# A change to a kernel

A Trainium2 kernel in raw Bass. Each change is traced through the code before it is run; then its result is given, and at the end why.

## The inputs

From the reference program:

~~~python
kernel_name = 'mk_decoder_preln_d1_seqx_r8_5bb291'
~~~

The reference program's inputs, by name, type and shape:

~~~text
x: float32 [8, 256, 128]
ctx_1024: float32 [8, 256, 128]
L0_attn_norm_w: float32 [128]
L0_attn_Wq: float32 [128, 1024]
L0_attn_Wkv: float32 [128, 2048]
L0_attn_Wout: float32 [1024, 128]
L0_attn_Wg: float32 [128, 16]
L0_ffn_Wg: float32 [128, 12]
L0_ffn_Wup: float32 [12, 128, 512]
L0_ffn_bup: float32 [12, 512]
L0_ffn_Wdown: float32 [12, 512, 128]
L0_ffn_bdown: float32 [12, 128]
~~~

## The kernel

This version passes the check below. Parts that the changes do not touch are left out, as marked.

~~~python
from contextlib import ExitStack
import numpy as np
import concourse.bass as bass
from concourse import mybir
F32 = mybir.dt.float32
F32R = mybir.dt.float32r
BF16 = mybir.dt.bfloat16
I32 = mybir.dt.int32
ALU = mybir.AluOpType
ACT = mybir.ActivationFunctionType
AX = mybir.AxisListType
P = 128
B, S, D = 8, 256, 128
T = S // P
NT = B * T
H, DH = 16, 64
PAIRS = H // 2
BLOCKS = 3
RH, RD = 16, 8
HALF = RH * RD * RD // 2
E, HID, TOPK = 12, 512, 3
HC = HID // P
N = B * S
SLOTS = 256
HALVES = SLOTS // P
TILES = (N * TOPK + E * (SLOTS - 1)) // SLOTS
EARLY = -(-((B - 2) * S * TOPK - E * (SLOTS - 1)) // SLOTS)
LATE = TILES - EARLY
DEPTH = 6
ROUNDS = -(-LATE // DEPTH)
CAP = N + SLOTS
PAD = S + SLOTS
ROWS = E * CAP + SLOTS
ROW = D + 2
SKIP = 1 << 20
FOUT = 4
SCALE = DH ** -0.5
# ... lines 38 to 44 left out
def retention_tables():
# ... lines 46 to 55 left out
    for s, g in ((scale, decay), (1.0 / scale, 1.0 / decay)):
        for f, w in ((np.cos(angle), np.ones(RD)), (np.sin(angle), sign)):
            t = np.repeat(f.astype(np.float64) * s, 2, axis=1) * w
            out.append((g[:, :, None] * t[:, None, :]).reshape(S, RH * RD))
    return np.stack(out).reshape(4, T, P, D).transpose(2, 0, 1, 3).astype(np.float32).copy()
def bc(ap, dim, n):
    shape = list(ap.shape)
    return ap.unsqueeze(dim).broadcast_to(shape[:dim] + [n] + shape[dim:])
def decoder(nc, x, ctx, norm_w, wq, wkv, wout, wg, f_wg, f_wup, f_bup, f_wdown, f_bdown, tables, out):
    with ExitStack() as stack:
        def sb(name, shape, dt=F32):
            return stack.enter_context(nc.sbuf_tensor(name, shape, dt))
        def bank(name):
            return stack.enter_context(nc.psum_tensor(name, [P, 512], F32))
        def sem(name):
            return stack.enter_context(nc.semaphore(name))
        x_all = sb("x_all", [P, NT, D])
        wq_sb = sb("wq_sb", [P, H * DH])
        wkv_sb = sb("wkv_sb", [P, 2 * H * DH])
        wout_sb = sb("wout_sb", [P, PAIRS, D])
        wg_sb = sb("wg_sb", [P, H])
        fwg_sb = sb("fwg_sb", [P, E])
        normw_sb = sb("normw_sb", [P, 1])
# ... lines 79 to 88 stand in the diff
        xN_hi = sb("xN_hi", [P, S], F32R)
        xN_lo = sb("xN_lo", [P, S], F32R)
        qk = sb("qk", [P, 2, S])
        ident = sb("ident", [P, P])
        ident16 = sb("ident16", [P, P], BF16)
        mask16 = sb("mask16", [P, 2, P], BF16)
        tri = sb("tri", [P, P])
        ones = sb("ones", [P, P])
        tri_r = sb("tri_r", [P, P], F32R)
        ones_r = sb("ones_r", [P, P], F32R)
        st6 = sb("st6", [P, NT, 6])
        mv = sb("mv", [P, NT, 2])
        rs1 = sb("rs1", [P, NT])
        ms = sb("ms", [P, NT])
        nwt = sb("nwt", [P, NT])
        nwa = sb("nwa", [P, NT])
        nwy = sb("nwy", [P, NT])
        xrn = sb("xrn", [P, T, D])
        gexp = sb("gexp", [P, T, H])
        gate1 = sb("gate1", [P, T, H])
        gate = sb("gate", [P, T, H])
        v_sb = sb("v_sb", [P, T, H, DH])
        nmx = sb("nmx", [P, 2, 2, 2])
# ... lines 112 to 117 left out
        x1b = sb("x1b", [P, T, D])
        x2b = sb("x2b", [P, T, D])
# ... lines 120 to 123 left out
        xn2 = sb("xn2", [P, T, D])
        xc3 = sb("xc3", [P, T, D])
        xn3 = sb("xn3", [P, T, D])
        xn3T = sb("xn3T", [P, S])
        ctx_b = sb("ctx_b", [P, T, D])
        kq1 = sb("kq1", [P, T, D])
        kq2 = sb("kq2", [P, T, D])
        kt = sb("kt", [P, T, D])
        qt = sb("qt", [P, T, D])
        kv = sb("kv", [P, T, 2, HALF])
        sum4 = sb("sum4", [P, HALF // RD, 4])
        sum2 = sb("sum2", [P, HALF // RD, 2])
        prod = sb("prod", [P, 2, HALF])
        ret = sb("ret", [P, T, D])
# ... lines 138 to 156 left out
        same = sb("same", [P, T, TOPK, E])
        samew = sb("samew", [P, T, TOPK, E])
        slot_i = sb("slot_i", [P, T, TOPK], I32)
        result_row = sb("result_row", [P, T, TOPK], I32)
        packed = sb("packed", [P, T, TOPK, ROW])
        padding = sb("padding", [P, PAD // P, ROW])
        count = sb("count", [P, E])
        steps256 = sb("steps256", [P, N // SLOTS])
        more = sb("more", [P, E, N // SLOTS])
        tiles_of = sb("tiles_of", [P, E])
        upto = sb("upto", [P, E, E])
        uptot = sb("uptot", [P, E, E])
        ends = sb("ends", [P, E])
        tau = sb("tau", [P, ROUNDS * DEPTH])
        real = sb("real", [P, ROUNDS * DEPTH])
        held = sb("held", [P, DEPTH])
        landed = sb("landed", [P, DEPTH], I32)
        past = sb("past", [P, LATE, E])
        moved = sb("moved", [P, LATE, E])
        eid = sb("eid", [P, LATE])
        rows = sb("rows", [P, LATE])
        whole = sb("whole", [P, E])
        begun = sb("begun", [P, E])
        ahead = sb("ahead", [P, E])
        used = sb("used", [P, E])
        base = sb("base", [P, E + 1])
        jump = sb("jump", [P, E])
        tau256 = sb("tau256", [P, LATE])
# ... lines 185 to 205 stand in the diff
        kv_last = wkv_sb[:, :].rearrange("p (t a n) -> p t a n", t=T, a=2)
        spare = sb("spare", [P, 1])
        spare_p = sb("spare_p", [P, 3 + T * TOPK])
        sc = stack.enter_context(nc.psum_tensor("sc", [P, 3, 512], F32))
        zb = bank("zb")
        tb = [bank("tb_a"), bank("tb_b")]
        ob = bank("ob")
        xb = bank("xb")
        ffn_up = [[sc[:, 0, :], sc[:, 2, :]], tb]
        ffn_T = sc[:, 1, :]
        def state_bank(b, half):
            return ob if b == B - 1 and half else xb
        def ffn_out(n):
            return ob if n > 1 and n % 2 == 0 else zb
        FIRST, OTHERS = slice(0, P), slice(P, H * DH)
        LAST_CHAIN = 3
        def score_bank(w, h):
# ... lines 223 to 232 stand in the diff
        consts_v = sem("consts_v")
        tables_ready = sem("tables_ready")
        pe_bup, a_bup, a_wqk = sem("pe_bup"), sem("a_bup"), sem("a_wqk")
        stat1 = sem("stat1")
        pe_S, pe_T, pe_PV, pe_Z, pe_XT, pe_G, pe_V, pe_OUT, pe_RET, pe_XN, pe_LG = (
            sem(n) for n in ("pe_S", "pe_T", "pe_PV", "pe_Z", "pe_XT", "pe_G", "pe_V", "pe_OUT",
                             "pe_RET", "pe_XN", "pe_LG"))
        v_nm, v_split, v_xlo, v_rg, v_norm, v_V, v_x1, v_x2, v_xn2, v_ret, v_xc3, v_xn3, v_lg, v_dl, v_xrn, v_chain = (
            sem(n) for n in ("v_nm", "v_split", "v_xlo", "v_rg", "v_norm", "v_V", "v_x1", "v_x2", "v_xn2", "v_ret", "v_xc3", "v_xn3",
                             "v_lg", "v_dl", "v_xrn", "v_chain"))
        a_P, a_PA, a_qk, a_hi_wv, a_PT, a_V, a_xT, a_xN, a_ge, a_xn3T, a_el = (
            sem(n) for n in ("a_P", "a_PA", "a_qk", "a_hi_wv", "a_PT", "a_V", "a_xT", "a_xN", "a_ge", "a_xn3T", "a_el"))
        a_kv, v_kv = sem("a_kv"), sem("v_kv")
        p_kv, p_q, p_sum, p_ret, p_pack, p_keep, p_cell, p_chain = (
            sem(n) for n in ("p_kv", "p_q", "p_sum", "p_ret", "p_pack", "p_keep", "p_cell", "p_chain"))
        pe_CNT, v_hit, v_filled, v_slot, v_pad, v_first, v_plan, v_fin = (sem(n) for n in ("pe_CNT", "v_hit", "v_filled", "v_slot", "v_pad", "v_first", "v_plan", "v_fin"))
        f_row = sem("f_row")
        f_T, f_hi, f_w, f_xg, f_up, f_gelu, f_dn, f_y, f_out = (
            sem(n) for n in ("f_T", "f_hi", "f_w", "f_xg", "f_up", "f_gelu", "f_dn", "f_y", "f_out"))
        xs = nc.dram_tensor("tokens_by_expert", (ROWS, ROW), F32, kind="Internal").ap()
        ys = nc.dram_tensor("results_by_token", (TOPK * N, D), F32, kind="Internal").ap()
        def at(b, per, k):
            if isinstance(b, tuple):
# ... lines 256 to 259 left out
                eng.wait_ge(s, value)
        def back(b):
            return (b[0], b[1] - 1) if isinstance(b, tuple) else b - 1
        def after(b):
            return (b[0], b[1] + 1) if isinstance(b, tuple) else b + 1
        def tile_of(b, t):
            return (b[0] * T + (b[1] * T + t)) if isinstance(b, tuple) else b * T + t
        def lagged(cur, prev, s, lag):
            b = cur if s >= lag else prev
            if b is None:
                return None
            return b, (s - lag) % PAIRS
        block = stack.enter_context(nc.Block())
        @block.sync
        def _(sp):
            x_v = x.rearrange("b (t p) d -> p (b t) d", p=P)
            sp.dma_start(x_all[:, 0:T, :], x_v[:, 0:T, :]).then_inc(ld_x, 16)
            sp.dma_start(wkv_sb[:, 0:H * DH], wkv[:, 0:H * DH]).then_inc(ld_wk, 16)
            sp.dma_start(wkv_sb[:, H * DH:], wkv[:, H * DH:]).then_inc(ld_wv, 16)
            sp.dma_start(x_all[:, T:NT, :], x_v[:, T:NT, :]).then_inc(ld_xs, 16)
            sp.dma_start(tab[:, :, :, :], tables).then_inc(ld_tab, 16)
            sp.dma_start(ctx_b[:, :, :], ctx[0].rearrange("(t p) d -> p t d", p=P)).then_inc(ld_ctx, 16)
            sp.dma_start(wout_sb[:, :, :], wout.rearrange("(c p) d -> p c d", p=P)).then_inc(ld_wo, 16)
# ... lines 283 to 308 stand in the diff
            sp.wait_ge(v_pad, 1)
            with sp.Fori(0, E) as i:
                r = sp.value_load(pad_row[0:1, bass.ds(i, 1)], min_val=0, max_val=E * CAP - PAD)
                sp.dma_start(xs[bass.ds(r, PAD), :].rearrange("(a p) w -> p a w", p=P), padding[:, :, :]).then_inc(padded, 16)
            for n in range(DEPTH, EARLY):
                load(n, first_plan, n)
            sp.wait_ge(v_plan, 1)
            for n in range(EARLY, TILES):
                load(n, plan, n - EARLY)
            sp.wait_ge(v_plan, 2)
            reached = [sp.value_load(landed[0:1, j:j + 1], min_val=HALVES * 16,
                                     max_val=len(range((EARLY + j) % DEPTH, TILES, DEPTH)) * HALVES * 16) for j in range(DEPTH)]
            for j in range(DEPTH):
                sp.wait_ge(scattered[(EARLY + j) % DEPTH], reached[j])
            y_v = ys.rearrange("(k n p) d -> p k n d", k=TOPK, p=P)
            for c in range(NT // FOUT):
                for k in range(TOPK):
                    n = slice(c * FOUT, (c + 1) * FOUT)
                    sp.dma_start(y3[c][:, k, :, :], y_v[:, k, n, :]).then_inc(ld_y[c], 16)
            out_v = out.rearrange("b (t p) d -> p (b t) d", p=P)
            for c in range(NT // FOUT):
                n = slice(c * FOUT, (c + 1) * FOUT)
                sp.wait_ge(f_out, c + 1)
                sp.dma_start(out_v[:, n, :], x_all[:, n, :]).then_inc(stored, 16)
            sp.wait_ge(stored, 16 * (NT // FOUT))
            for u in range(DEPTH):
                sp.wait_ge(scattered[u], len(range(u, TILES, DEPTH)) * HALVES * 16)
        @block.gpsimd
        def _(pool):
# ... lines 338 to 356 left out
            pool.iota(steps256[:, :], [[SLOTS, N // SLOTS]], base=0, channel_multiplier=0, **exact).then_inc(tables_ready, 1)
            pool.iota(tau256[:, :], [[SLOTS, LATE]], base=0, channel_multiplier=0, **exact).then_inc(tables_ready, 1)
            pool.iota(tau[:, :], [[1, ROUNDS * DEPTH]], base=0, channel_multiplier=0, **exact).then_inc(tables_ready, 1)
            pool.iota(result_row[:, :, :], [[P, T], [N, TOPK]], base=0, channel_multiplier=1).then_inc(tables_ready, 1)
            pool.memset(padding[:, :, 0:D], 0.0)
            pool.memset(padding[:, :, D + 1:ROW], 0.0).then_inc(tables_ready, 1)
            pool.iota(padding[:, :, D:D + 1].bitcast(I32), [[0, PAD // P], [0, 1]], base=SKIP, channel_multiplier=0).then_inc(tables_ready, 1)
# ... lines 364 to 366 left out
            pool.dma_start(xs[E * CAP:ROWS, :].rearrange("(a p) w -> p a w", p=P), padding[:, 0:SLOTS // P, :]).then_inc(dispatched, 16)
            pool.memset(spare_p[:, :], 0.0).then_inc(p_cell, 1)
            pool.wait_ge(ld_tab, 16)
# ... lines 370 to 372 left out
            def rotate(b, link0, src, dst, which):
# ... lines 374 to 381 left out
                return pool.tensor_tensor(dst[:, :, :], kq1[:, :, :], kq2[:, :, :], ALU.add)
            def keys(b, at_b, link0):
                pool.wait_ge(ld_ctx, at(b, 16, 16))
# ... lines 385 to 396 left out
            def retained(b, t):
                for half in range(2):
# ... lines 399 to 402 left out
                    pool.tensor_tensor(q4, pr[:, :, 0:4], pr[:, :, 4:8], ALU.add).then_inc(p_sum, 1)
                    pool.wait_ge(p_sum, at(b, 8, n + 1))
                    pool.tensor_tensor(q2, q4[:, :, 0:2], q4[:, :, 2:4], ALU.add).then_inc(p_sum, 1)
                    pool.wait_ge(p_sum, at(b, 8, n + 2))
                    pool.tensor_tensor(ret[:, t, half * 64:(half + 1) * 64], q2[:, :, 0], q2[:, :, 1], ALU.add).then_inc(p_ret, 1)
# ... lines 408 to 414 left out
            def pack(b):
                pool.wait_ge(v_xn3, at(b, 1, 1))
                wait(pool, dispatched, at(b, 16 * T * TOPK, 16))
                carry(0)
                for t in range(T):
                    ins = pool.tensor_copy(packed[:, t, :, 0:D], bc(xn3[:, t, :], 1, TOPK))
                ins.then_inc(p_pack, 1)
            def send(b, n):
                t, k = divmod(n, TOPK)
                pool.indirect_dma_start(
                    out=xs, out_offset=bass.IndirectOffsetOnAxis(ap=slot_i[:, t, k:k + 1], axis=0),
# ... lines 426 to 432 left out
            def dispatch(b):
                begin(b)
                for n in range(T * TOPK):
                    send(b, n)
            def keep(b):
                pool.wait_ge(v_x2, at(b, 1, 1))
                carry(2)
                pool.tensor_copy(x_all[:, bass.ds(tile_of(b, 0), T), :], x2b[:, :, :]).then_inc(p_keep, 1)
# ... lines 441 to 476 left out
            def scatter(n):
# ... lines 478 to 481 left out
                for a in range(HALVES):
                    pool.indirect_dma_start(
                        out=ys, out_offset=bass.IndirectOffsetOnAxis(ap=row_i[:, u, a:a + 1], axis=0),
                        in_=y_sb[:, u, a, :], in_offset=None,
                        bounds_check=TOPK * N - 1, oob_is_err=False).then_inc(scattered[u], 16)
# ... lines 487 to 502 left out
        def _(act):
            act.dma_start(wq_sb[:, :], wq).then_inc(ld_wq, 16)
            act.dma_start(normw_sb[:, :], norm_w.rearrange("(p a) -> p a", a=1)).then_inc(ld_n, 16)
            act.dma_start(wg_sb[:, :], wg).then_inc(ld_g, 16)
            def high_q(c):
                act.activation(wqk_hi[:, 0, c], wq_sb[:, c], ACT.Copy, scale=SCALE).then_inc(a_wqk, 1)
            def high_k(c):
                act.activation(wqk_hi[:, 1, c], wkv_sb[:, c], ACT.Copy).then_inc(a_wqk, 1)
            def xT_out(b):
                act.wait_ge(pe_XT, at(b, 1, 1))
                act.activation(xN[:, :], zb[:, S:2 * S], ACT.Copy, scale=normw_sb[:, 0:1])
                act.activation(xN_hi[:, :], zb[:, S:2 * S], ACT.Copy, scale=normw_sb[:, 0:1]).then_inc(a_xN, 1)
            def next_x(b):
                act.wait_ge(v_xlo, at(b, 1, 1))
                if b != 0:
                    act.wait_ge(pe_Z, at(back(b), PAIRS, PAIRS))
                act.activation(xT_hi[:, :], xN_hi[:, :], ACT.Copy)
                act.activation(xT_lo[:, :], xN_lo[:, :], ACT.Copy).then_inc(a_xT, 1)
            def qk_out(b, s):
                act.wait_ge(pe_Z, at(b, PAIRS, s + 1))
                act.activation(qk[:, :, :].rearrange("p h j -> p (h j)"), zb[:, :], ACT.Copy).then_inc(a_qk, 1)
            def probs(b, s):
                act.wait_ge(v_nm, at(b, PAIRS, s + 1))
                w = s % 2
                for h in (1, 0):
                    k, n = score_bank(w, h), score_place(w, h)
                    act.activation(p_sb[:, w, h, 0:P], sc[:, k, S:S + P], ACT.Exp, bias=nmx[:, w, 0, n:n + 1],
                                   accum_out=total[:, w, 0, h:h + 1])
                    act.activation(p_sb[:, w, h, P:3 * P], sc[:, k, 0:S], ACT.Exp, bias=nmx[:, w, 1, n:n + 1],
                                   accum_out=total[:, w, 1, h:h + 1]).then_inc(a_PA if h else a_P, 1)
            def pT_out(b, s):
                act.wait_ge(pe_T, at(b, PAIRS, s + 1))
                wait(act, v_norm, at(b, PAIRS, s - 1))
                for h in range(2):
                    ins = act.activation(pT[:, s % 2, h, :], tb[h][:, :], ACT.Copy)
                ins.then_inc(a_PT, 1)
            def v_out(b, n, src, t, half):
                act.wait_ge(pe_V, at(b, 4, n))
                act.activation(v_sb[:, t, half * 8:half * 8 + 8, 0:DH], src[:, :].rearrange("p (h d) -> p h d", h=8), ACT.Copy).then_inc(a_V, 1)
            def kv_high(b, t):
                act.wait_ge(p_kv, at(b, T, t + 1))
                act.activation(kv_hi[:, t, :, :], kv[:, t, :, :], ACT.Copy).then_inc(a_kv, 1)
            def step(cur, prev, nxt, s):
# ... lines 546 to 554 left out
                if prev is not None and s == 7:
                    act.wait_ge(pe_XN, at(prev, 1, 1))
                    act.activation(xn3T[:, :], xb[:, 0:S], ACT.Copy).then_inc(a_xn3T, 1)
                if cur is not None:
                    if s == 7 and nxt is not None:
                        next_x(nxt)
                    if s == 0:
                        act.wait_ge(pe_G, at(cur, 1, 1))
                        act.activation(gexp[:, :, :].rearrange("p t h -> p (t h)"), xb[:, 32:32 + T * H], ACT.Exp, scale=-1.0).then_inc(a_ge, 1)
# ... lines 564 to 576 left out
            act.wait_ge(ld_wq, 16)
            high_q(FIRST)
            act.wait_ge(ld_wk, 16)
            high_k(FIRST)
            act.wait_ge(ld_n, 16)
            xT_out(0)
            high_q(OTHERS)
            high_k(OTHERS)
            qk_out(0, 0)
            next_x(0)
            act.wait_ge(ld_wv, 16)
            act.activation(wv_hi[:, :], wkv_sb[:, H * DH:], ACT.Copy).then_inc(a_hi_wv, 1)
            for s in range(PAIRS):
                if s == 4:
                    act.wait_ge(pe_bup, 1)
                    act.activation(bup_sb[:, :, :].rearrange("p e c -> p (e c)"), xb[:, 0:E * HC], ACT.Copy).then_inc(a_bup, 1)
                    act.wait_ge(consts, 5)
                    act.wait_ge(consts_v, 1)
                    act.activation(tri_r[:, :], tri[:, :], ACT.Copy)
                    act.activation(ones_r[:, :], ones[:, :], ACT.Copy)
                step(0, None, 1, s)
            with act.Fori(0, B - 2) as i:
                for s in range(PAIRS):
# ... lines 600 to 621 stand in the diff
            def tile(n):
                if n + 1 < TILES:
# ... lines 624 to 630 stand in the diff
            for n in range(LAST_CHAIN):
                tile(n)
            act.wait_ge(pe_XN, B)
            act.activation(xn3T[:, :], xb[:, 0:S], ACT.Copy).then_inc(a_xn3T, 1)
            act.wait_ge(v_dl, B)
            act.activation(el[:, :, :], dl[:, :, :], ACT.Exp).then_inc(a_el, 1)
            for n in range(LAST_CHAIN, TILES):
                tile(n)
        @block.tensor
        def _(pe):
            pe.wait_ge(consts, 1)
            def x_T(b):
                pe.wait_ge(v_xrn, at(b, 1, 1))
                for t in range(T):
                    ins = pe.transpose(zb[:, S + t * P:S + (t + 1) * P], xrn[:, t, :], ident[:, :])
                ins.then_inc(pe_XT, 1)
            def split_product(o, lhs, rhs, last):
                for n, (l, m) in enumerate(((0, 0), (0, 1), (1, 0))):
                    ins = pe.matmul(o, lhs[l], rhs[m], start=(n == 0), stop=(last and n == 2), skip_group_check=True)
                return ins
            def qk_of(b, s, nxt):
                if s == 0:
                    pe.wait_ge(v_xlo, at(b, 1, 1))
# ... lines 654 to 663 left out
                for n in range(2):
                    ins = split_product(zb[:, n * S:(n + 1) * S], (wqk_hi[:, n, c], wqk_lo[:, n, c]),
                                        (xT_hi[:, :], xT_lo[:, :]) if s else (xN_hi[:, :], xN_lo[:, :]), True)
                ins.then_inc(pe_Z, 1)
            def scores(b, s):
# ... lines 669 to 673 left out
                for h in range(2):
                    if h:
                        wait(pe, a_PA, at(b, PAIRS, s))
                    pe.matmul(sc[:, score_bank(w, h), P:P + S].rearrange("p (a j) -> p a j", a=2), ident16[:, :],
                              mask16[:, :, :], start=True, stop=False, skip_group_check=True)
                pe.wait_ge(a_qk, at(b, PAIRS, s + 1))
                for t, o, n in ((1, 0, S), (0, S, P)):
                    for h in range(2):
                        r = slice(h * DH, (h + 1) * DH)
                        ins = pe.matmul(sc[:, score_bank(w, h), o:o + n], qk[r, 0, t * P:(t + 1) * P], qk[r, 1, 0:n],
                                        start=False, stop=(t == 0), skip_group_check=True)
# ... lines 685 to 700 left out
            def weigh(b, s):
# ... lines 702 to 706 left out
                for t in range(T):
                    for h in range(2):
                        ins = pe.matmul(ob[h * DH:(h + 1) * DH, t * P:S], v_sb[:, t, 2 * s + h, :],
                                        pT[:, s % 2, h, t * S:(2 + t) * P], start=(t == 0), stop=(t == 1), skip_group_check=True)
                ins.then_inc(pe_PV, 1)
            def expert_biases():
                pe.wait_ge(ld_wo, 48)
                pe.wait_ge(a_V, 1)
                pe.transpose(xb[:, 0:E * HC], bup_rows[:, :], ident[0:E * HC, 0:E * HC]).then_inc(pe_bup, 1)
            def gates(b, older):
                if older is not None:
                    pe.wait_ge(v_lg, at(older, 1, 1))
                else:
                    pe.wait_ge(ld_g, 16)
                for t in range(T):
                    ins = pe.matmul(xb[:, 32 + t * H:32 + (t + 1) * H], xN[:, t * P:(t + 1) * P], wg_sb[:, :], start=True, stop=True)
                ins.then_inc(pe_G, 1)
            def values(b, prev):
                if b == 0:
                    pe.wait_ge(v_split, 5)
                plan = ((zb, 1, 1), (xb, 0, 0), (tb[0], 0, 1), (tb[1], 1, 0))
                for n, (dst, t, half) in enumerate(plan):
# ... lines 729 to 737 left out
                    split_product(dst[:, :], (xT_hi[:, c], xT_lo[:, c]), (wv_hi[:, k], wv_lo[:, k]), True).then_inc(pe_V, 1)
            def project(cur, b, pairs):
# ... lines 740 to 745 left out
                for s in pairs:
                    for t in range(T):
                        ins = pe.matmul(xb[:, t * P:(t + 1) * P], oT[:, s, t, :], wout_sb[:, s, :],
                                        start=(t == 0 and s == 0), stop=(s == PAIRS - 1), skip_group_check=True)
                return ins
            def state(b, t, half):
# ... lines 752 to 768 left out
                parts = [(tri_r, m, t) for m in (kv_hi, kv_lo)] + [(ones_r, m, 0) for m in (kv_hi, kv_lo) if t]
# ... lines 770 to 817 left out
                    x_T(nxt)
                if cur is not None:
                    if s == 1:
                        values(cur, prev)
                if prev is None and s == 3:
                    expert_biases()
                if prev is not None:
                    if s in (4, 5):
                        state(prev, s - 4, 1)
                if older is not None:
                    counts(cur, older)
            def batch(cur, prev, nxt):
                for s in range(1, PAIRS):
                    step(cur, prev, nxt, None, s)
                step(nxt, cur, None, prev, 0)
            x_T(0)
            qk_of(0, 0, None)
            step(0, None, 1, None, 0)
            batch(0, None, 1)
            with pe.Fori(0, B - 2) as i:
                batch((i, 1), (i, 0), (i, 2))
            for s in range(1, PAIRS):
# ... lines 840 to 846 stand in the diff
                ins.then_inc(f_T, 1)
            def up(n):
                pe.wait_ge(f_xg, n + 1)
                wait(pe, f_gelu, 2 * (n - 1))
                for k in range(HC):
                    c = slice(k * P, (k + 1) * P)
                    ins = split_product(ffn_up[n % 2][k // 2][:, (k % 2) * SLOTS:(k % 2 + 1) * SLOTS],
                                        (wup_hi[:, n % 2, c], wup_lo[:, n % 2, c]),
                                        (xgT_hi[:, n % 2, :], xgT_lo[:, n % 2, :]), True)
# ... lines 856 to 871 stand in the diff
            weigh(b, PAIRS - 2)
            counts(None, b - 1)
            weigh(b, PAIRS - 1)
            turn_tokens(1)
            project(None, b, range(PAIRS)).then_inc(pe_OUT, 1)
            up(0)
            state(b, 0, 0)
            state(b, 0, 1)
            turn_tokens(2)
            down(0)
            up(1)
            state(b, 1, 0)
            state(b, 1, 1)
            turn_tokens(3)
            down(1)
            up(2)
            ffn_in(b)
            logits(b)
            down(2)
            counts(None, b)
            for n in range(LAST_CHAIN, TILES):
                if n + 1 < TILES:
# ... lines 894 to 899 left out
        def _(dve):
# ... lines 901 to 903 left out
            dve.memset(pick[:, :, TOPK:MAX8], NEG).then_inc(consts_v, 1)
# ... lines 905 to 907 left out
            def rsqrt(link, out_, val, n):
                y, a, t = nwy[:, 0:n], nwa[:, 0:n], nwt[:, 0:n]
                link(dve.tensor_single_scalar(t.bitcast(I32), val.bitcast(I32), 1, ALU.logical_shift_right))
                link(dve.tensor_scalar(y.bitcast(I32), t.bitcast(I32), -1.0, MAGIC, ALU.mult, ALU.add))
                for k in range(3):
                    link(dve.scalar_tensor_tensor(a, y, -0.5, y, ALU.mult, ALU.mult))
                    link(dve.scalar_tensor_tensor(t, a, 1.0, val, ALU.mult, ALU.mult))
                    link(dve.scalar_tensor_tensor(y if k < 2 else out_, t, 1.5, y, ALU.add, ALU.mult))
# ... lines 916 to 928 left out
            def first_scale(a, z):
                link1(dve.tensor_scalar(ms[:, a:z], mv[:, a:z, 1], 1.0 + RMS_EPS, LN_EPS * RMS_EPS, ALU.mult, ALU.add))
                rsqrt(link1, rs1[:, a:z], ms[:, a:z], z - a)
            dve.wait_ge(ld_x, 16)
# ... lines 933 to 945 left out
            def norm_in(b):
                wait(dve, pe_XT, at(b, 1, 0))
                for t in range(T):
                    n = tile_of(b, t)
                    ins = dve.tensor_scalar(xrn[:, t, :], x_all[:, bass.ds(n, 1), :].rearrange("p a d -> p (a d)"),
                                            mv[:, bass.ds(n, 1), 0], rs1[:, bass.ds(n, 1)], ALU.subtract, ALU.mult)
# ... lines 952 to 957 left out
            def x_low(b):
                dve.wait_ge(a_xN, at(b, 1, 1))
                dve.tensor_tensor(xN_lo[:, :], xN[:, :], xN_hi[:, :], ALU.subtract).then_inc(v_xlo, 1)
            def ratio(b, s, link):
                if s == 0:
                    dve.wait_ge(a_ge, at(b, 1, 1))
                    link(dve.tensor_scalar(gate1[:, :, :], gexp[:, :, :], 1.0, None, ALU.add))
# ... lines 965 to 967 left out
                dve.tensor_tensor(rg[:, s % 2, :, :].rearrange("p t (h d) -> p t h d", h=2), bc(rr[:, :, :], 3, DH),
                                  bc(gate[:, :, 2 * s:2 * s + 2], 3, DH), ALU.mult).then_inc(v_rg, 1)
# ... lines 970 to 973 left out
            def v_out(b, n, src, t, half):
                dve.wait_ge(pe_V, at(b, 4, n))
                dve.tensor_copy(v_sb[:, t, half * 8:half * 8 + 8, 0:DH], src[:, :].rearrange("p (h d) -> p h d", h=8)).then_inc(v_V, 1)
            def centre(link, src, dst):
# ... lines 978 to 983 left out
                for t in range(T):
                    ins = dve.tensor_scalar(dst[:, t, :], src[:, t, :], bmv[:, t, 0:1], None, ALU.subtract)
                return ins
            def deviation(link, dst):
                link(dve.tensor_scalar(dst[:, :], bmv[:, :, 1], LN_EPS, None, ALU.add))
                rsqrt(link, dst[:, :], dst[:, :], T)
            def first_residual(b, link):
                dve.wait_ge(pe_OUT, at(b, 1, 1))
                ins = dve.tensor_tensor(x1b[:, :, :], x_all[:, bass.ds(tile_of(b, 0), T), :],
                                        xb[:, 0:S].rearrange("p (t d) -> p t d", t=T), ALU.add)
# ... lines 994 to 996 left out
            def kv_low(b, t):
                dve.wait_ge(a_kv, at(b, T, t + 1))
                dve.tensor_tensor(kv_lo[:, t, :, :], kv[:, t, :, :], kv_hi[:, t, :, :], ALU.subtract).then_inc(v_kv, 1)
# ... lines 1000 to 1010 left out
            def add_state(t, half, link):
                link(dve.tensor_reduce(ret[:, t, half * 64:(half + 1) * 64], prod[:, half, :].rearrange("p (n d) -> p n d", d=RD), AX.X, ALU.add))
            def second_residual(b, link):
                dve.wait_ge(p_ret, at(b, 4, 4 if b != B - 1 else 2))
                for t in range(T):
                    ins = dve.scalar_tensor_tensor(x2b[:, t, :], ret[:, t, :], brs[:, t:t + 1], x1b[:, t, :], ALU.mult, ALU.add)
# ... lines 1017 to 1023 left out
            def route_a(b, link):
# ... lines 1025 to 1032 left out
                dve.tensor_tensor(dl[:, :, :], lg[:, :, 0:E], bc(top[:, :, 0], 2, E), ALU.subtract).then_inc(v_dl, 1)
            def choose(link):
                link(dve.tensor_copy(pick[:, :, 0:TOPK], top[:, :, 0:TOPK]), carry=True)
# ... lines 1036 to 1040 left out
            def route_b(b, link):
                dve.wait_ge(pe_CNT, at(b, 1, 1))
                link(dve.tensor_tensor(place[:, :, :], xb[:, 64:64 + T * E].rearrange("p (t e) -> p t e", t=T),
                                       bc(filled[:, :], 1, T), ALU.add))
                dve.tensor_tensor(slot1[:, :, :], place[:, :, :], hit[:, :, :], ALU.mult)
                dve.tensor_tensor(filled[:, :], filled[:, :], xb[:, 64 + T * E:64 + 3 * E], ALU.add).then_inc(v_filled, 1)
                dve.wait_ge(a_el, at(b, 1, 1))
                link(dve.tensor_tensor(hw[:, :, :], hit[:, :, :], el[:, :, :], ALU.mult))
                link(dve.tensor_reduce(es[:, :], hw[:, :, :], AX.X, ALU.add))
                link(dve.reciprocal(er[:, :], es[:, :]))
                dve.tensor_tensor(cwb[:, :, :], hw[:, :, :], bc(er[:, :], 2, E), ALU.mult)
            def route_c(b, link):
# ... lines 1053 to 1056 left out
                wait(dve, dispatched, at(b, 16 * T * TOPK, 16))
                link(ins)
                dve.tensor_scalar(slot_i[:, :, :], last3[:, :, 0:TOPK], -1.0, None, ALU.add)
                link(dve.tensor_tensor(same[:, :, :, :], bc(slot1[:, :, :], 2, TOPK), bc(last3[:, :, 0:TOPK], 3, E), ALU.is_equal))
                dve.tensor_copy(packed[:, :, :, D].bitcast(I32), result_row[:, :, :])
                link(dve.tensor_tensor(samew[:, :, :, :], same[:, :, :, :], bc(cwb[:, :, :], 2, TOPK), ALU.mult))
                dve.tensor_reduce(packed[:, :, :, D + 1], samew[:, :, :, :], AX.X, ALU.add).then_inc(v_slot, 1)
                link(dve.tensor_scalar(result_row[:, :, :], result_row[:, :, :], float(S), None, ALU.add))
# ... lines 1065 to 1115 left out
            def low_q(c):
                dve.scalar_tensor_tensor(wqk_lo[:, 0, c], wq_sb[:, c], SCALE, wqk_hi[:, 0, c], ALU.mult, ALU.subtract).then_inc(v_split, 1)
            def low_k(c):
                dve.tensor_tensor(wqk_lo[:, 1, c], wkv_sb[:, c], wqk_hi[:, 1, c], ALU.subtract).then_inc(v_split, 1)
# ... lines 1120 to 1131 left out
            dve.tensor_tensor(wv_lo[:, :], wkv_sb[:, H * DH:], wv_hi[:, :], ALU.subtract).then_inc(v_split, 1)
            dve.wait_ge(ld_xs, 16)
# ... lines 1134 to 1145 left out
            M = N // SLOTS
            def tile_ends(link, todo):
                link(dve.tensor_tensor(uptot[:, :, :], upto[:, :, :], bc(todo, 1, E), ALU.mult))
                link(dve.tensor_reduce(ends[:, :], uptot[:, :, :], AX.X, ALU.add))
            def tile_rows(link, total, n, table):
                link(dve.tensor_tensor(begun[:, :], total, ends[:, :], ALU.subtract))
                link(dve.scalar_tensor_tensor(base[:, 0:E], begun[:, :], float(SLOTS), region[:, :], ALU.mult, ALU.add))
                link(dve.tensor_tensor(jump[:, :], base[:, 1:E + 1], base[:, 0:E], ALU.subtract))
                link(dve.tensor_tensor(past[:, 0:n, :], bc(ends[:, :], 1, n), bc(tau[:, 0:n], 2, E), ALU.is_le))
                link(dve.tensor_tensor(moved[:, 0:n, :], past[:, 0:n, :], bc(jump[:, :], 1, n), ALU.mult))
                dve.tensor_reduce(eid[:, 0:n], past[:, 0:n, :], AX.X, ALU.add)
                link(dve.tensor_reduce(rows[:, 0:n], moved[:, 0:n, :], AX.X, ALU.add))
                dve.tensor_scalar(table[:, 1, :], eid[:, 0:n], float(E - 1), None, ALU.min)
                link(dve.tensor_tensor(rows[:, 0:n], rows[:, 0:n], tau256[:, 0:n], ALU.add))
                return dve.tensor_scalar(table[:, 0, :], rows[:, 0:n], base[:, 0:1], float(E * CAP), ALU.add, ALU.min)
            def early_plan(part, link):
                if part == 0:
                    link(dve.scalar_tensor_tensor(count[:, :], filled[:, :], float(1 - SLOTS), region[:, :], ALU.add, ALU.subtract))
                    link(dve.tensor_tensor(more[:, :, :], bc(count[:, :], 2, M), bc(steps256[:, :], 1, E), ALU.is_gt))
                    link(dve.tensor_reduce(whole[:, :], more[:, :, :], AX.X, ALU.add))
                if part == 1:
                    tile_ends(link, whole[:, :])
                    link(dve.tensor_tensor(ahead[:, :], ends[:, :], whole[:, :], ALU.subtract))
                    link(dve.tensor_scalar(ahead[:, :], ahead[:, :], -1.0, float(EARLY), ALU.mult, ALU.add))
                    link(dve.scalar_tensor_tensor(used[:, :], ahead[:, :], 0.0, whole[:, :], ALU.max, ALU.min))
                if part == 2:
                    tile_rows(link, whole[:, :], EARLY, first_plan).then_inc(v_first, 1)
            def late_plan(link):
                link(dve.tensor_tensor(count[:, :], filled[:, :], region[:, :], ALU.subtract))
                link(dve.tensor_tensor(more[:, :, :], bc(count[:, :], 2, M), bc(steps256[:, :], 1, E), ALU.is_gt))
                link(dve.tensor_reduce(whole[:, :], more[:, :, :], AX.X, ALU.add))
                link(dve.tensor_tensor(tiles_of[:, :], whole[:, :], used[:, :], ALU.subtract))
                tile_ends(link, tiles_of[:, :])
                tile_rows(link, whole[:, :], LATE, plan).then_inc(v_plan, 1)
            def tiles_held(link):
                link(dve.tensor_scalar(real[:, :], tau[:, :], ends[:, E - 1:E], None, ALU.is_lt))
                link(dve.tensor_reduce(held[:, :], real[:, :].rearrange("p (g u) -> p u g", u=DEPTH), AX.X, ALU.add))
                done = [len(range((EARLY + j) % DEPTH, EARLY, DEPTH)) for j in range(DEPTH)]
# ... lines 1184 to 1208 stand in the diff
            b = B - 1
            link = chain()
            for s in range(2, PAIRS):
                step(b, b - 1, None, None, s, link)
                if s < 5:
                    early_plan(s - 2, link)
            for s in range(2):
                step(None, b, None, b - 1, s, link)
            dve.wait_ge(v_filled, B)
            dve.tensor_copy(pad_row[:, :], filled[:, :]).then_inc(v_pad, 1)
            first_residual(b, link)
            tokens(1)
            deviation(link, brs)
            read_state(b, 0, 0)
            read_state(b, 0, 1)
            tokens(2)
            results(0)
            for half in range(2):
                read_state(b, 1, half)
                dve.wait_ge(v_ret, at(b, 4, half + 3))
                add_state(1, half, link)
            second_residual(b, link)
            tokens(3)
# ... lines 1232 to 1241 left out
            for n in range(LAST_CHAIN, TILES):
# ... lines 1243 to 1246 left out
                if n == EARLY:
# ... lines 1248 to 1255 left out
            for c in range(NT // FOUT):
                dve.wait_ge(ld_y[c], 16 * TOPK)
                n = slice(c * FOUT, (c + 1) * FOUT)
                for k in range(TOPK):
                    ins = dve.tensor_tensor(x_all[:, n, :], x_all[:, n, :], y3[c][:, k, :, :], ALU.add)
                    if k < TOPK - 1:
# ... lines 1262 to 1265 left out
def kernel(**inputs):
# ... lines 1267 to 1273 left out
    for name, a in arrays.items():
        args.append(nc.dram_tensor(name, a.shape, mybir.dt.from_np(a.dtype), kind="ExternalInput").ap())
    args.append(nc.dram_tensor("out_0", (B, S, D), F32, kind="ExternalOutput").ap())
# ... lines 1277 to 1279 left out
~~~

## The check

Each version is built for the chip and then run in the instruction-level simulator with its race detector on. The run must end, and the outputs must be finite and agree with the reference within bounds. A version can fail by a data race, a semaphore race, a deadlock, NaN or inf, wrong values, a read of memory that it has not written, or a refusal by the build. The simulator fills memory that was never written with NaN and refuses most reads of bytes that still belong to an earlier tile. The race detector takes semaphore waits and drains, with what follows from them, as order. Queue order serves between TensorE's matmuls and transposes, except in the row-tile case below; on another engine it does not order a compute instruction's write after an earlier compute instruction's read, whatever the distance. It also counts as data races, when nothing orders them, two engines on one PSUM bank and 32-partition quadrant, reads included; two matmuls from different row tiles of one tiling mode into one bank and quadrant; and two Pool instructions in which different Q7 cores both read or both write the same 16 partitions, the cores being counted from each operand's start partition. A wait on an engine's compute instruction covers its earlier compute instructions. Most reads of SBUF or PSUM bytes last written under another tensor's name are refused, padding included.

## Change 1, to the kernel above

~~~diff
--- before.py
+++ after.py
@@ -79,10 +79,6 @@
         tab = sb("tab", [P, 4, T, D])
         bup_sb = sb("bup_sb", [P, E, HC])
         bup_rows = sb("bup_rows", [E * HC, P])
-        wqk_hi = sb("wqk_hi", [P, 2, H * DH], F32R)
-        wqk_lo = sb("wqk_lo", [P, 2, H * DH], F32R)
-        wv_hi = sb("wv_hi", [P, H * DH], F32R)
-        wv_lo = sb("wv_lo", [P, H * DH], F32R)
         xT_hi = sb("xT_hi", [P, S], F32R)
         xT_lo = sb("xT_lo", [P, S], F32R)
         xN = sb("xN", [P, S])
@@ -185,21 +181,25 @@
         first_plan = sb("first_plan", [P, 2, EARLY], I32)
         plan = sb("plan", [P, 2, LATE], I32)
         pad_row = sb("pad_row", [P, E], I32)
-        wup_sb = sb("wup_sb", [P, DEPTH, HID])
-        wdn_sb = sb("wdn_sb", [P, DEPTH, HC, D])
+        wup_all = sb("wup_all", [P, E, HID])
+        wdn_all = sb("wdn_all", [P, E, HC, D])
         row_i = sb("row_i", [P, DEPTH, HALVES], I32)
         weight = sb("weight", [P, DEPTH, HALVES])
         bdn_sb = sb("bdn_sb", [P, E, D])
-        xg = sb("xg", [P, DEPTH, HALVES, ROW])
+        with nc.sbuf_tensor("wv_hi", [P, H * DH], F32R) as wv_hi, nc.sbuf_tensor("wv_lo", [P, H * DH], F32R) as wv_lo:
+            pass
         wup_hi = sb("wup_hi", [P, 2, HID], F32R)
         wup_lo = sb("wup_lo", [P, 2, HID], F32R)
+        with nc.sbuf_tensor("wqk_hi", [P, 2, H * DH], F32R) as wqk_hi, nc.sbuf_tensor("wqk_lo", [P, 2, H * DH], F32R) as wqk_lo:
+            pass
+        xg = sb("xg", [P, DEPTH, HALVES, ROW])
         xgT_hi = sb("xgT_hi", [P, 2, SLOTS], F32R)
         xgT_lo = sb("xgT_lo", [P, 2, SLOTS], F32R)
+        y_sb = sb("y_sb", [P, DEPTH, HALVES, D])
         with nc.sbuf_tensor("kv_hi", [P, T, 2, HALF], F32R) as kv_hi, nc.sbuf_tensor("kv_lo", [P, T, 2, HALF], F32R) as kv_lo:
             pass
         hT = sb("hT", [P, 2, HC, SLOTS])
         y_in = sb("y_in", [P, TOPK * FOUT * D])
-        y_sb = sb("y_sb", [P, DEPTH, HALVES, D])
         y3 = [a[:, 0:TOPK * FOUT * D].rearrange("p (k n d) -> p k n d", k=TOPK, n=FOUT) for a in (
             wkv_sb, y_in,
             p_sb[:, :, :, :].rearrange("p a h k -> p (a h k)"), pT[:, :, :, :].rearrange("p a h k -> p (a h k)"))]
@@ -223,10 +223,9 @@
             return 1 if h else 2 * w
         def score_place(w, h):
             return score_bank(w, h) - w
-        ld_x, ld_xs, ld_wq, ld_wk, ld_wv, ld_wo, ld_n, ld_g, ld_tab, ld_bd, ld_ctx, stored = (
-            sem(n) for n in ("ld_x", "ld_xs", "ld_wq", "ld_wk", "ld_wv", "ld_wo", "ld_n", "ld_g", "ld_tab", "ld_bd", "ld_ctx", "stored"))
+        ld_x, ld_xs, ld_wq, ld_wk, ld_wv, ld_wo, ld_n, ld_g, ld_tab, ld_bd, ld_ctx, ld_up, ld_dn, stored = (
+            sem(n) for n in ("ld_x", "ld_xs", "ld_wq", "ld_wk", "ld_wv", "ld_wo", "ld_n", "ld_g", "ld_tab", "ld_bd", "ld_ctx", "ld_up", "ld_dn", "stored"))
         ld_e = [sem(f"ld_e{u}") for u in range(DEPTH)]
-        ld_d = [sem(f"ld_d{u}") for u in range(DEPTH)]
         scattered = [sem(f"scattered{u}") for u in range(DEPTH)]
         dispatched, padded, ld_y = sem("dispatched"), sem("padded"), [sem(f"ld_y{c}") for c in range(NT // FOUT)]
         consts = sem("consts")
@@ -283,26 +282,24 @@
             sp.dma_start(fwg_sb[:, :], f_wg).then_inc(ld_wo, 16)
             sp.dma_start(bup_rows[:, :], f_bup.rearrange("e (c p) -> (e c) p", p=P)).then_inc(ld_wo, 16)
             sp.dma_start(bdn_sb[:, :, :], f_bdown.rearrange("(a e) d -> a e d", a=1).broadcast_to([P, E, D])).then_inc(ld_bd, 16)
+            sp.dma_start(wup_all[:, :, :], f_wup.rearrange("e d n -> d e n")).then_inc(ld_up, 16)
+            for e in range(E):
+                sp.dma_start(wdn_all[:, e, :, :], f_wdown[e].rearrange("(c p) d -> p c d", p=P)).then_inc(ld_dn, 16)
             ctx_v = ctx.rearrange("b (t p) d -> b p t d", p=P)
             with sp.Fori(0, B - 1) as i:
                 sp.wait_ge(p_kv, at((i, 1), T, 0))
                 sp.dma_start(ctx_b[:, :, :], ctx_v[bass.ds(i + 1, 1)].rearrange("a p t d -> p (a t) d")).then_inc(ld_ctx, 16)
-            dn_v = f_wdown.rearrange("e (c p) d -> e p c d", p=P)
             def load(n, table, k):
                 u = n % DEPTH
                 if n >= DEPTH:
                     sp.wait_ge(f_row, n - DEPTH + 1)
                 r = sp.value_load(table[0:1, 0, k:k + 1], min_val=0, max_val=E * CAP)
-                e = sp.value_load(table[0:1, 1, k:k + 1], min_val=0, max_val=E - 1)
-                sp.dma_start(wup_sb[:, u, :], f_wup[bass.ds(e, 1)].rearrange("a p n -> p (a n)")).then_inc(ld_e[u], 16)
                 if n == 0:
+                    sp.wait_ge(pe_Z, B * PAIRS)
                     sp.wait_ge(dispatched, (1 + (B - 2) * T * TOPK) * 16)
                 if n == EARLY:
                     sp.wait_ge(dispatched, (1 + B * T * TOPK) * 16)
                 sp.dma_start(xg[:, u, :, :], xs[bass.ds(r, SLOTS), :].rearrange("(a p) w -> p a w", p=P)).then_inc(ld_e[u], 16)
-                if n >= DEPTH:
-                    sp.wait_ge(f_dn, n - DEPTH + 1)
-                sp.dma_start(wdn_sb[:, u, :, :], dn_v[bass.ds(e, 1)].rearrange("a p c d -> p (a c) d")).then_inc(ld_d[u], 16)
             sp.wait_ge(v_first, 1)
             for n in range(DEPTH):
                 load(n, first_plan, n)
@@ -600,22 +597,24 @@
                     step((i, 1), (i, 0), (i, 2), s)
             for s in range(PAIRS):
                 step(B - 1, B - 2, None, s)
+            expert = {}
             def gelu(n):
-                if n == EARLY:
-                    act.wait_ge(v_plan, 1)
-                table, k = (first_plan, n) if n < EARLY else (plan, n - EARLY)
-                x = act.value_load(table[0:1, 1, k:k + 1], min_val=0, max_val=E - 1)
                 for j in range(2):
                     act.wait_ge(f_up, 2 * n + j + 1)
                     for m in range(2):
                         c = 2 * j + m
                         ins = act.activation(hT[:, n % 2, c, :], ffn_up[n % 2][j][:, m * SLOTS:(m + 1) * SLOTS],
-                                             ACT.Gelu, bias=bup_sb[:, bass.ds(x, 1), c:c + 1].rearrange("p a c -> p (a c)"))
+                                             ACT.Gelu, bias=bup_sb[:, bass.ds(expert[n], 1), c:c + 1].rearrange("p a c -> p (a c)"))
                     ins.then_inc(f_gelu, 1)
             def up_high(n):
-                u = n % DEPTH
-                act.wait_ge(ld_e[u], (n // DEPTH + 1) * 32)
-                act.activation(wup_hi[:, n % 2, :], wup_sb[:, u, :], ACT.Copy).then_inc(f_w, 1)
+                if n == 0:
+                    act.wait_ge(v_first, 1)
+                    act.wait_ge(ld_up, 16)
+                if n == EARLY:
+                    act.wait_ge(v_plan, 1)
+                table, k = (first_plan, n) if n < EARLY else (plan, n - EARLY)
+                expert[n] = act.value_load(table[0:1, 1, k:k + 1], min_val=0, max_val=E - 1)
+                act.activation(wup_hi[:, n % 2, :], wup_all[:, bass.ds(expert[n], 1), :].rearrange("p a n -> p (a n)"), ACT.Copy).then_inc(f_w, 1)
             def tokens_high(n):
                 act.wait_ge(f_T, n + 1)
                 act.activation(xgT_hi[:, n % 2, :], ffn_T[:, 0:SLOTS], ACT.Copy).then_inc(f_hi, 1)
@@ -624,7 +623,6 @@
                     up_high(n + 1)
                     tokens_high(n + 1)
                 gelu(n)
-            act.wait_ge(v_first, 1)
             up_high(0)
             tokens_high(0)
             pT_out(B - 1, PAIRS - 1)
@@ -840,7 +838,7 @@
                 step(B - 1, B - 2, None, None, s)
             def turn_tokens(n):
                 u = n % DEPTH
-                pe.wait_ge(ld_e[u], (n // DEPTH + 1) * 32)
+                pe.wait_ge(ld_e[u], (n // DEPTH + 1) * 16)
                 wait(pe, f_xg, n)
                 for a in range(HALVES):
                     ins = pe.transpose(ffn_T[:, a * P:(a + 1) * P], xg[:, u, a, 0:D], ident[:, :])
@@ -856,16 +854,22 @@
                     if k % 2:
                         ins.then_inc(f_up, 1)
             def down(n):
-                u = n % DEPTH
+                if n == 0:
+                    pe.wait_ge(v_first, 1)
+                    pe.wait_ge(ld_dn, E * 16)
+                if n == EARLY:
+                    pe.wait_ge(v_plan, 1)
+                table, j = (first_plan, n) if n < EARLY else (plan, n - EARLY)
+                e = pe.value_load(table[0:1, 1, j:j + 1], min_val=0, max_val=E - 1)
                 pe.wait_ge(f_gelu, 2 * (n + 1))
                 wait(pe, f_y, n if n == 1 else n - 1)
                 if n == 2:
                     pe.wait_ge(v_ret, B * 4)
-                pe.wait_ge(ld_d[u], (n // DEPTH + 1) * 16)
-                for a in range(HALVES):
-                    for k in range(HC):
+                for k in range(HC):
+                    for a in range(HALVES):
                         ins = pe.matmul(ffn_out(n)[:, a * D:(a + 1) * D], hT[:, n % 2, k, a * P:(a + 1) * P],
-                                        wdn_sb[:, u, k, :], start=(k == 0), stop=(k == HC - 1))
+                                        wdn_all[:, bass.ds(e, 1), k, :].rearrange("p a d -> p (a d)"),
+                                        start=(k == 0 and a == 0), stop=(k == HC - 1), skip_group_check=True)
                 ins.then_inc(f_dn, 1)
             b = B - 1
             turn(b, PAIRS - 1)
@@ -1184,25 +1188,30 @@
                 for j, n in enumerate(done):
                     ins = dve.tensor_scalar(landed[:, j:j + 1], held[:, j:j + 1], float(n), float(HALVES * 16), ALU.add, ALU.mult)
                 ins.then_inc(v_plan, 1)
+            expert = {}
             def tokens(n):
                 u = n % DEPTH
                 dve.wait_ge(f_hi, n + 1)
                 dve.tensor_tensor(xgT_lo[:, n % 2, :], ffn_T[:, 0:SLOTS], xgT_hi[:, n % 2, :], ALU.subtract)
+                if n == 0:
+                    dve.wait_ge(v_first, 1)
+                if n == EARLY:
+                    dve.wait_ge(v_plan, 1)
+                table, k = (first_plan, n) if n < EARLY else (plan, n - EARLY)
+                expert[n] = dve.value_load(table[0:1, 1, k:k + 1], min_val=0, max_val=E - 1)
                 dve.wait_ge(f_w, n + 1)
-                dve.tensor_tensor(wup_lo[:, n % 2, :], wup_sb[:, u, :], wup_hi[:, n % 2, :], ALU.subtract).then_inc(f_xg, 1)
+                dve.tensor_tensor(wup_lo[:, n % 2, :], wup_all[:, bass.ds(expert[n], 1), :].rearrange("p a n -> p (a n)"), wup_hi[:, n % 2, :], ALU.subtract).then_inc(f_xg, 1)
                 if n >= DEPTH:
                     dve.wait_ge(scattered[u], n // DEPTH * 16 * HALVES)
                 dve.tensor_copy(row_i[:, u, :], xg[:, u, :, D].bitcast(I32))
                 dve.tensor_copy(weight[:, u, :], xg[:, u, :, D + 1]).then_inc(f_row, 1)
             def results(n):
                 u = n % DEPTH
-                table, k = (first_plan, n) if n < EARLY else (plan, n - EARLY)
                 if n == 0:
                     dve.wait_ge(ld_bd, 16)
-                x = dve.value_load(table[0:1, 1, k:k + 1], min_val=0, max_val=E - 1)
                 dve.wait_ge(f_dn, n + 1)
                 link(dve.tensor_tensor(y_sb[:, u, :, :], ffn_out(n)[:, 0:HALVES * D].rearrange("p (a d) -> p a d", a=HALVES),
-                                  bdn_sb[:, bass.ds(x, 1), :].broadcast_to([P, HALVES, D]), ALU.add))
+                                  bdn_sb[:, bass.ds(expert[n], 1), :].broadcast_to([P, HALVES, D]), ALU.add))
                 for a in range(HALVES):
                     ins = dve.tensor_scalar(y_sb[:, u, a, :], y_sb[:, u, a, :], weight[:, u, a:a + 1], None, ALU.mult)
                 ins.then_inc(f_y, 1)
~~~

### Trace

1. Hunks in order.
 - Allocation: `wqk_hi/lo` and `wv_hi/lo` lose their own space. `wup_sb`/`wdn_sb` (6 slots) become `wup_all`/`wdn_all` (12 experts). The `wv` pair shares bytes with `wup_hi/lo`, and the `wqk` pair with `xg`, `xgT_hi/lo`, `y_sb`.
 - Semaphores: `ld_d` (6) go, `ld_up` and `ld_dn` come.
 - SP: 13 weight loads early. `load` keeps only `xg`, gains `pe_Z >= B * PAIRS`, loses the `f_dn` wait.
 - ACT: the expert index is read in `up_high` and kept for `gelu`.
 - PE: `turn_tokens` waits multiples of 16. `down` reads the index, swaps loops and sets `start` once.
 - DVE: the index is read in `tokens` and used in `results`.

2. Constants. EARLY = ceil((6·256·3 − 12·255)/256) = ceil(1548/256) = 7. TILES = 9204//256 = 35, LATE = 28, DEPTH = 6.

3. Layout of the shared bytes. `wv_hi` and `wv_lo` are 4096 B each, and `wup_hi`, `wup_lo` are 2·512·4 = 4096 B each, so they coincide. The `wqk` pair is 8192 + 8192 = 16384 B. Over it lie `xg` 6·2·130·4 = 6240, `xgT` 2048 + 2048, and `y_sb` 6144, in all 16480. The last 96 B of `y_sb` pass the end of `wqk_lo`, but `kv_hi` is allocated after `y_sb`, so these bytes have no other owner. `hT` still sits on `kv_hi` and `y_in` (6144) on `kv_lo`, as before relative to each other.

4. Space. The old tail: 24576 (wqk, wv) + 24576 (wup_sb, wdn_sb) + 8192 + 10336 + 20480 (hT, y_in, y_sb) = 88160. The new tail: 49152 + 8192 + 16480 + 16384 (kv pair is the peak over hT + y_in = 14336) = 90208. Growth is 2048 B. The full total needs tensors in left-out lines and cannot be formed. A rough sum of the visible ones leaves the kernel near the top of the usable 208 KiB, so this stays a residual risk.

5. Can `xg` land on `wqk` while PE still reads it? `pe_Z` is incremented once per `qk_of`, 8 per batch, so 64 means the last matmul on `wqk_hi/lo` is done. `sp.wait_ge(pe_Z, B * PAIRS)` stands before the n=0 `xg` DMA, and every later `xg` DMA follows it on SP. The early ACT writers and DVE readers of `wqk` feed those same matmuls. Ordered.

6. Does that wait make a cycle? The first use of `xg` on PE is `turn_tokens`, whose `def` comes after the loop over `step(B - 1, ...)`, so no call can precede batch 7's steps. The call for n=0 is not in the printed lines; it must lie behind a call after the def, such as `turn(b, PAIRS - 1)`. ACT's `qk_out` for batch 7 runs in its steps, before `up_high(0)`. SP's context loop for the batches precedes `load`. No cycle appears.

7. The other tenants of `wqk`: `xgT_hi` is written after `f_T`, hence after the transpose of landed `xg`; `xgT_lo` after `f_hi`; `y_sb` after `f_dn`. All inherit step 5's order.

8. `wup_hi` over `wv_hi`. PE reads `wv` in `values(cur, prev)` at s=1. `up_high(0)` runs after ACT finished batch 7's steps, where `pT_out` and `qk_out` waited on later PE instructions (`pe_T`, `pe_Z`) of that batch, which cover `values`. DVE's early read of `wv_hi` for `wv_lo` is ahead of `pe.wait_ge(v_split, 5)`. `wup_lo` is written by DVE after `f_w`. Both slots are fully written under the new names before reading.

9. Reuse of `wup_hi[n % 2]`. In `tile(n)`, `up_high(n + 1)` follows `gelu(n - 1)`, which waited `f_up >= 2n`, so `up(n-1)` is complete; it had waited `f_xg >= n`, so DVE's read is past too. Example n=3: slot 0 is rewritten after `f_up >= 6`, i.e. `up(2)` done.

10. `wup_all` readiness: ACT waits `ld_up` 16, the full count of one DMA. DVE has no `ld_up` wait, but `f_w >= n + 1` follows ACT's. `wdn_all`: twelve DMAs share `ld_dn`, and PE waits 192, the sum of all, so the Trainium skill's (DMA page) warning about partial counts from DMAs in flight together does not bite. These buffers are never rewritten, so losing the `f_dn` wait costs nothing.

11. `ld_e`: one DMA per use now, 16 each. Load 6 goes to slot 0 after `f_row >= 1`; `f_row` follows `f_hi`, which follows `f_T`, so PE and DVE readers are done and 32 cannot be met early. The n=6 wait is (1+1)·16 = 32. The last, n=34: slot 4, (5+1)·16 = 96, and slot 4 has tiles 4,10,16,22,28,34: six. Matches.

12. Moved `v_plan` waits. ACT now waits `v_plan >= 1` in `up_high(7)`, inside `tile(6)` before `gelu(6)`. Formerly `up_high(7)` waited for `load(7)`, which SP issues after `sp.wait_ge(v_plan, 1)`, so the dependency already existed. DVE waits on its own `v_plan` in `tokens(7)`; could `late_plan` come after it? The call is in left-out lines, but `tokens(7)` already needed `f_hi` 8, hence `xg` tile 7, hence `v_plan`, so the call precedes it. PE's `down(7)` comes later still.

13. Index contents. `table[:, 1, :]` is written before the `table[:, 0, :]` instruction carrying `v_first`/`v_plan`, so a wait covers it. Each engine waits before its first early and first late load. `tiles_held` does not write the table. DVE's `expert[n]` is set by `tokens(n)` before `results(n)`.

14. `down` flags. For tile 0: k=0,a=0 starts in `zb`, clearing bits for the 2 KiB bank on all four quadrants. k=0,a=1 has `start=False` on columns 128..255, whose bits are clear, so it overwrites; k=1..3 accumulate in both. The PSUM page allows exactly this: first flag only once, groups on disjoint columns. Writers per column are four, with correct stationary slices of `hT[:, n % 2, k, ...]`. Bank waits `f_y` and `v_ret` remain.

15. Operand shapes: `wdn_all[:, ds(e,1), k, :]` is [128,1,128] flattened to [128,128] in SBUF, unit step, fp32 like `hT`. `wup_all[:, ds, :]` flattens to [128,512]. `f_wup` as "d e n" has 512-element runs, 128·12 rows over 16 engines, far below 65,535 descriptors. PE gains register loads; ACT and DVE keep values for only a tile or two, though the dict holds the Python objects.

16. Weighing. No race, cycle or wrong sum follows from printed lines. The riskiest new access is the `xg` DMA over `wqk`, closed by `sp.wait_ge(pe_Z, B * PAIRS)`. The residue is build risk: 2048 B more SBUF and register use. The forecast is a pass.

Verdict before the run: it passes the check (chance of passing: 84 in 100).

### Result

The version read memory that it had not written, or went out of bounds.

~~~text
RuntimeError: Attempt to read data for sbuf tensor kv_lo (id: 134) accessed memory that's potentially conflicting with
  - spare (line 67, 
~~~

## Trying a fix

The message is cut after "spare (line 67,". It says that a read of `kv_lo` meets bytes that `spare` holds too. `kv_hi` and `kv_lo` take 2·2·512·4 = 8192 B each, 16384 B, and give them up at `pass`. `hT` (8192 B) and `y_in` (6144 B) refill only 14336 B. Formerly `y_sb` (6144 B) followed and filled the last 2048 B. The change moved `y_sb` ahead of the pair, so `spare` and `spare_p` now start 6144 B into `kv_lo`. `spare_p` is written by `pool.memset(spare_p[:, :], 0.0)`; the writers of `spare` are likely in left-out lines. Both need bytes outside every reused range. Putting `y_sb` back would leave `kv_hi` on the tail of `wqk_lo`; allocating the spares after `bdn_sb` avoids both overlaps.

~~~diff
--- before.py
+++ after.py
@@ -187,4 +187,6 @@
         weight = sb("weight", [P, DEPTH, HALVES])
         bdn_sb = sb("bdn_sb", [P, E, D])
+        spare = sb("spare", [P, 1])
+        spare_p = sb("spare_p", [P, 3 + T * TOPK])
         with nc.sbuf_tensor("wv_hi", [P, H * DH], F32R) as wv_hi, nc.sbuf_tensor("wv_lo", [P, H * DH], F32R) as wv_lo:
             pass
@@ -205,6 +207,4 @@
             p_sb[:, :, :, :].rearrange("p a h k -> p (a h k)"), pT[:, :, :, :].rearrange("p a h k -> p (a h k)"))]
         kv_last = wkv_sb[:, :].rearrange("p (t a n) -> p t a n", t=T, a=2)
-        spare = sb("spare", [P, 1])
-        spare_p = sb("spare_p", [P, 3 + T * TOPK])
         sc = stack.enter_context(nc.psum_tensor("sc", [P, 3, 512], F32))
         zb = bank("zb")
~~~

Both spares now precede the first released pair, so no temporary tensor shares their bytes, and nothing printed is allocated in SBUF after `y_in`. The later tensors move together, which keeps their mutual overlaps. The peak grows by the two small tensors, about 96 B with padding, probably within the remaining room. The first message may have hidden an ordering fault in the expert phase, but the traced waits on `pe_Z`, `f_w`, `ld_dn` and `v_plan` hold, so a pass is likely. Chance of passing: 85 in 100.

The patched version passed the check.

The pass confirms that moving both spares out of the released ranges cures the fault. It adds no wait and keeps every part of the change; it costs the spares' own bytes beyond the peak. Where `spare` is written remains a guess at left-out lines, marked as likely. The pass covers the patched version as a whole and proves no single wait on its own; the patched version was not run on a chip.

## Why change 1 failed

The rule is the check's: most reads of SBUF or PSUM bytes last written under another tensor's name are refused. Before the change `hT`, `y_in` and `y_sb` covered 20480 B, more than the 16384 B of the `kv` pair, so the allocations after them began beyond it. The element lost first is that of `kv_lo[:, 1, 1, :]` at index 0, which `kv_low` writes and `state` reads on PE. The writes of `spare` stand in left-out lines; where one lands between those two, as the refusal implies, a chip (not run) would read the overwritten value as well, because the two tensors share these bytes. How far the result moves depends on the value left in `spare`.

The trace in hindsight. Step 3 failed: "`hT` still sits on `kv_hi` and `y_in` (6144) on `kv_lo`, as before relative to each other". But it asked only what covers the freed `wqk` bytes to the end, and not what follows `y_in` over the rest of `kv_lo`. Step 4 held the decisive numbers, "kv pair is the peak over hT + y_in = 14336", yet booked the 2048 B difference as space. As a peak the sum holds, but later allocations resume at 14336, so the last 2048 B under that peak are not reserved. The 2048 B of growth that steps 4 and 16 named only as a build risk thus also measured the uncovered part. Step 16 was wrong to leave only build risk as the residue and to forecast a pass. The trace never visited `spare` and `spare_p`, the next printed allocations. `pool.memset(spare_p[:, :], 0.0)` among early work showed that `spare_p` is no late tenant that waits for `kv_lo` to be dead.

To carry over. When tensors are freed at build time so that later ones overlay them, add up the bytes of the later ones until they cover the freed region, and name every allocation that begins inside it. Each of these is safe only if its use and the freed tensor's use of the shared bytes do not overlap in time. Repeat this for every overlay whose followers a change moves.
